# A change to a kernel

A Trainium2 kernel in Tile. Each change is traced through the code before it is run; then its result is given, and at the end why.

## The inputs

From the reference program:

~~~python
kernel_name = 'mk_macaron_d1_jaxref_r8_ac37a9'
_drawn_inputs = setup_inputs
def setup_inputs(seed: int=0):
    np.random.seed(seed)
    _w = jnp.asarray
    def _L0_attn_setup():
        import jax, jax.numpy as jnp
        import numpy as np
        D_MODEL = 128
        NUM_HEADS = 16
        D_K = D_MODEL // NUM_HEADS
        BATCH, SEQ = (2, 256)
        key = jax.random.key(seed)
        k = jax.random.split(key, 5)
        std = np.sqrt(2.0 / (D_MODEL + D_MODEL)).astype(np.float32)
        return {'x': jax.random.normal(k[0], (BATCH, SEQ, D_MODEL), dtype=jnp.float32), 'WQ': jax.random.normal(k[1], (D_MODEL, D_MODEL), dtype=jnp.float32) * std, 'WK': jax.random.normal(k[2], (D_MODEL, D_MODEL), dtype=jnp.float32) * std, 'WV': jax.random.normal(k[3], (D_MODEL, D_MODEL), dtype=jnp.float32) * std, 'WO': jax.random.normal(k[4], (D_MODEL, D_MODEL), dtype=jnp.float32) * std}
    _L0_attn_in = _L0_attn_setup()
    def _L0_ffn_setup():
        import jax, jax.numpy as jnp
        import numpy as np
        B, T, D, H, E, TOPK = (2, 256, 128, 256, 8, 2)
        key = jax.random.key(seed)
        ks = jax.random.split(key, 5)
        s_in = 1.0 / np.sqrt(D)
        s_hid = 1.0 / np.sqrt(H)
        return {'x': jax.random.normal(ks[0], (B, T, D), dtype=jnp.float32), 'gate_w': jax.random.normal(ks[1], (E, D), dtype=jnp.float32) * s_in, 'w1': jax.random.normal(ks[2], (E, H, D), dtype=jnp.float32) * s_in, 'w2': jax.random.normal(ks[3], (E, D, H), dtype=jnp.float32) * s_hid, 'w3': jax.random.normal(ks[4], (E, H, D), dtype=jnp.float32) * s_in}
    _L0_ffn_in = _L0_ffn_setup()
    _d = {'L0_attn_x': _L0_attn_in['x'], 'L0_attn_WQ': _L0_attn_in['WQ'], 'L0_attn_WK': _L0_attn_in['WK'], 'L0_attn_WV': _L0_attn_in['WV'], 'L0_attn_WO': _L0_attn_in['WO'], 'L0_ffn_gate_w': _L0_ffn_in['gate_w'], 'L0_ffn_w1': _L0_ffn_in['w1'], 'L0_ffn_w2': _L0_ffn_in['w2'], 'L0_ffn_w3': _L0_ffn_in['w3']}
    _x0 = _d['L0_attn_x']
    _d['L0_attn_x'] = jax.random.normal(jax.random.fold_in(jax.random.key(seed), 1), (16, 256, 128), dtype=_x0.dtype)
    del _x0
    return _d
def setup_inputs(seed=0):
    import zlib
    import numpy as np
    out = dict(_drawn_inputs(seed))
    spreads = {}
    factors = {}
    for name, (base, spread) in spreads.items():
        noise = np.random.default_rng([zlib.crc32(name.encode()), seed]).standard_normal(out[name].shape)
        drawn = base * np.exp(spread * noise) if base else spread * noise
        out[name] = jnp.asarray(drawn.astype(out[name].dtype))
    for name, factor in factors.items():
        out[name] = (out[name] * factor).astype(out[name].dtype)
    return out
~~~

## The kernel

This version passes the check below.

~~~python
import itertools
from contextlib import ExitStack
import concourse.bass as bass
import concourse.tile as tile
from concourse import mybir
from concourse.bass import ts
from concourse.masks import make_identity
from concourse._compat import with_exitstack
FP = mybir.dt.float32
BF = mybir.dt.bfloat16
I32 = mybir.dt.int32
AF = mybir.ActivationFunctionType
ALU = mybir.AluOpType
AX = mybir.AxisListType
PSUM = bass.MemoryType.PSUM
P = 128
NB, SEQ, D = 16, 256, 128
NH, DK = 16, 8
NE, NHID = 8, 256
NHC = NHID // P
NG = NH // 4
BLK = 512
NBLK = NB * SEQ // BLK
TPB = BLK // P
NT = NB * SEQ // P
EPS = 1e-5
NHALF = 2
HBLK = NBLK // NHALF
HT = NT // NHALF
JG = 3
NJG = 13
NJ = JG * NJG
MASKED = -1e30
@with_exitstack
def macaron_kernel(
    ctx: ExitStack,
    tc: tile.TileContext,
    x: bass.AP,
    wq: bass.AP,
    wk: bass.AP,
    wv: bass.AP,
    wo: bass.AP,
    gate_w: bass.AP,
    w1: bass.AP,
    w3: bass.AP,
    w2: bass.AP,
    out: bass.AP,
):
    nc = tc.nc
    const = ctx.enter_context(tc.tile_pool(name="const", bufs=1))
    xpool = ctx.enter_context(tc.tile_pool(name="xpool", bufs=1))
    tpool = ctx.enter_context(tc.tile_pool(name="tpool", bufs=2))
    work = ctx.enter_context(tc.tile_pool(name="work", bufs=2))
    small = ctx.enter_context(tc.tile_pool(name="small", bufs=3))
    xs = []
    for t in range(NBLK):
        xs.append(xpool.tile([P, TPB, D], FP, tag=f"x{t}", name=f"x{t}"))
    def load_x(h):
        for t in range(h * HBLK, (h + 1) * HBLK):
            nc.sync.dma_start(
                out=xs[t], in_=x[ts(t, BLK), :].rearrange("(c p) d -> p c d", p=P)
            )
    sorted_x = [tc.dram_tile([NJ * P, D], FP, name=f"sorted_x{h}") for h in range(NHALF)]
    sorted_y = [tc.dram_tile([NJ * P, D], FP, name=f"sorted_y{h}") for h in range(NHALF)]
    zeros = const.tile([P, NJG * D], FP)
    nc.vector.memset(zeros, 0.0)
    def clear(h):
        rows = sorted_x[h].rearrange("(p c) d -> p (c d)", p=P)
        for n in range(JG):
            nc.sync.dma_start(out=rows[:, ts(n, NJG * D)], in_=zeros)
    gw_sb = const.tile([D, NE], FP)
    nc.scalar.dma_start(out=gw_sb, in_=gate_w)
    load_x(0)
    clear(0)
    load_x(1)
    w13_sb = const.tile([D, NE, 2, NHID], FP)
    w2_sb = const.tile([P, NHC, NE, D], FP)
    w13_f = w13_sb.rearrange("d e w h -> d (e w h)")
    w2_f = w2_sb.rearrange("p c e d -> p (c e d)")
    for n, w in enumerate((w1, w3)):
        nc.sync.dma_start(out=w13_sb[:, :, n, :], in_=w.rearrange("d (e h) -> d e h", h=NHID))
    nc.sync.dma_start(out=w2_sb, in_=w2)
    clear(1)
    wq_sb = const.tile([D, NG, P], FP)
    wk_sb = const.tile([D, NG, P], FP)
    wv_sb = const.tile([D, D], FP)
    wo_sb = const.tile([D, D], FP)
    nc.sync.dma_start(out=wq_sb.rearrange("d g c -> d (g c)"), in_=wq)
    nc.sync.dma_start(out=wk_sb.rearrange("d g c -> d (g c)"), in_=wk)
    nc.sync.dma_start(out=wv_sb, in_=wv)
    nc.sync.dma_start(out=wo_sb, in_=wo)
    ident = const.tile([P, P], FP)
    make_identity(nc, ident)
    ident_b = const.tile([P, P], BF)
    nc.vector.tensor_copy(ident_b, ident)
    mask_f = const.tile([P, P], FP)
    nc.gpsimd.memset(mask_f, 0.0)
    nc.gpsimd.affine_select(
        out=mask_f,
        in_=mask_f,
        compare_op=ALU.is_ge,
        fill=MASKED,
        base=0,
        pattern=[[-1, P]],
        channel_multiplier=1,
    )
    mask_two = const.tile([P, 2, P], BF)
    for i in range(2):
        nc.vector.tensor_copy(mask_two[:, i, :], mask_f)
    mask_qk = mask_two.rearrange("p i c -> p (i c)")
    k_bias = const.tile([P, 1], FP)
    nc.vector.tensor_reduce(k_bias, ident[:, DK::32], AX.X, ALU.add, negate=True)
    neg_half = const.tile([P, TPB], FP)
    nc.gpsimd.memset(neg_half, -0.5)
    rank = const.tile([P, HT, NE], FP)
    for e in range(NE):
        nc.gpsimd.memset(rank[:, :, e], float(NE - e))
    ones_b = const.tile([P, P], BF)
    nc.vector.memset(ones_b, 1.0)
    before_f = const.tile([P, P], FP)
    nc.gpsimd.memset(before_f, 1.0)
    nc.gpsimd.affine_select(
        out=before_f,
        in_=before_f,
        compare_op=ALU.is_gt,
        fill=0.0,
        base=0,
        pattern=[[1, P]],
        channel_multiplier=-1,
    )
    before_b = const.tile([P, P], BF)
    nc.vector.tensor_copy(before_b, before_f)
    zero8 = const.tile([P, NE], FP)
    nc.vector.memset(zero8, 0.0)
    scans = []
    for i in range(2):
        sc = const.tile([P, NE + HT, NE], FP, tag=f"scan{i}", name=f"scan{i}")
        nc.vector.memset(sc, 0.0)
        scans.append(sc)
    jgrid_i = const.tile([1, NJG * 4, NE], I32)
    nc.gpsimd.iota(
        jgrid_i, pattern=[[JG, NJG], [1, 4], [0, NE]], base=0, channel_multiplier=0
    )
    jgrid = const.tile([1, NJG * 4, NE], FP)
    nc.vector.tensor_copy(jgrid, jgrid_i)
    logits = const.tile([P, NT, NE], FP)
    def moments(t):
        xt = xs[t]
        st = small.tile([P, TPB, 6], FP, tag="bnst", name="st")
        mv = small.tile([P, TPB, 2], FP, tag="bnmv", name="mv")
        for c in range(TPB):
            nc.vector.bn_stats(st[:, c, :], xt[:, c, :])
            nc.vector.bn_aggr(mv[:, c, :], st[:, c, :])
        ve = small.tile([P, TPB], FP, tag="ve", name="ve")
        nc.vector.tensor_scalar(ve, mv[:, :, 1], EPS, None, ALU.add)
        rstd = small.tile([P, TPB], FP, tag="rstd", name="rstd")
        nc.gpsimd.tensor_tensor(rstd, ve, neg_half, ALU.pow)
        return mv, rstd
    def normed_by(t, mv, rstd):
        xn = xpool.tile([P, TPB, D], FP, tag=f"xn{t}", name=f"xn{t}")
        for c in range(TPB):
            nc.vector.tensor_scalar(
                xn[:, c, :],
                xs[t][:, c, :],
                mv[:, c, 0:1],
                rstd[:, c : c + 1],
                ALU.subtract,
                ALU.mult,
            )
        return xn
    def norm(t):
        return normed_by(t, *moments(t))
    def transposed(t, xn, ps):
        pt = ps.tile([P, BLK], FP, tag="misc", name="pt")
        for c in range(TPB):
            nc.tensor.transpose(pt[:, ts(c, P)], xn[:, c, :], ident)
        xnT = tpool.tile([D, BLK], FP, tag=f"xnT{t % 2}", name=f"xnT{t}")
        nc.scalar.copy(xnT, pt)
        return xnT
    def gate_logits(t, xnT, ps):
        pl = ps.tile([P, TPB, NE], FP, tag="misc", name="pl")
        for c in range(TPB):
            nc.tensor.matmul(
                out=pl[:, c, :], lhsT=xnT[:, ts(c, P)], rhs=gw_sb, start=True, stop=True
            )
        nc.vector.tensor_copy(logits[:, ts(t, TPB), :], pl)
    def route(h, ps):
        full = [P, HT, NE]
        lg = logits[:, ts(h, HT), :]
        def new(name, shape=full, dt=FP, bufs=2):
            return work.tile(shape, dt, tag=f"g_{name}", name=name, bufs=bufs)
        def over(v):
            return v.unsqueeze(2).to_broadcast(full)
        def first_max(v, n):
            m = new(f"m{n}", [P, HT])
            nc.vector.tensor_reduce(m, v, AX.X, ALU.max)
            r = new(f"r{n}")
            nc.vector.tensor_tensor(r, v, over(m), ALU.is_equal)
            nc.vector.tensor_tensor(r, r, rank, ALU.mult)
            rm = new(f"rm{n}", [P, HT])
            nc.vector.tensor_reduce(rm, r, AX.X, ALU.max)
            hot = new(f"hot{n}")
            nc.vector.tensor_tensor(hot, r, over(rm), ALU.is_equal)
            return m, hot
        m1, hot1 = first_max(lg, 1)
        rest = new("rest")
        nc.vector.scalar_tensor_tensor(rest, hot1, -3.0e38, lg, ALU.mult, ALU.add)
        m2, hot2 = first_max(rest, 2)
        both = new("both", full, BF)
        nc.vector.tensor_tensor(both, hot1, hot2, ALU.add)
        bf = both.rearrange("p t e -> p (t e)")
        pc = ps.tile([P, HT, NE], FP, tag="misc", name="pc")
        nc.tensor.matmul(
            out=pc.rearrange("p t e -> p (t e)"), lhsT=ones_b, rhs=bf, start=True, stop=True
        )
        pos = ps.tile([P, HT, NE], FP, tag="misc", name="pos")
        nc.tensor.matmul(
            out=pos.rearrange("p t e -> p (t e)"), lhsT=before_b, rhs=bf, start=True, stop=True
        )
        src = scans[0]
        nc.vector.tensor_copy(src[:, NE:, :], pc)
        for n in range(4):
            dst = scans[(n + 1) % 2]
            s = 1 << n
            nc.vector.tensor_tensor(
                dst[:, NE:, :], src[:, NE:, :], src[:, NE - s : NE - s + HT, :], ALU.add
            )
            src = dst
        count = src[:, NE + HT - 1, :]
        ci = new("ci", [P, NE], I32)
        nc.vector.tensor_scalar(ci, count, float(P - 1), None, ALU.add)
        nc.vector.tensor_scalar(ci, ci, 7, None, ALU.arith_shift_right)
        nt = new("nt", [P, NE])
        nc.vector.tensor_copy(nt, ci)
        upto = new("upto", [P, NE])
        nc.vector.tensor_tensor_scan(upto, nt, zero8, 0.0, ALU.add, ALU.add)
        base = new("base", [P, NE])
        nc.vector.tensor_tensor(base, upto, nt, ALU.subtract)
        row = new("row")
        nc.vector.scalar_tensor_tensor(
            row,
            base.unsqueeze(1).to_broadcast(full),
            float(P),
            src[:, NE - 1 : NE - 1 + HT, :],
            ALU.mult,
            ALU.add,
        )
        nc.vector.tensor_tensor(row, row, pos, ALU.add)
        rows = new("rows", [P, 2, HT])
        pick = new("pick")
        for n, hot in enumerate((hot1, hot2)):
            nc.vector.tensor_tensor(pick, hot, row, ALU.mult)
            nc.vector.tensor_reduce(rows[:, n, :], pick, AX.X, ALU.add)
        rowi = new("rowi", [P, 2, HT], I32)
        nc.vector.tensor_copy(rowi, rows)
        past = new("past", [1, NJG * 4, NE])
        nc.vector.tensor_tensor(
            past, jgrid, upto[0:1, :].unsqueeze(1).to_broadcast([1, NJG * 4, NE]), ALU.is_ge
        )
        ej = new("ej", [1, NJG * 4])
        nc.vector.tensor_reduce(ej, past, AX.X, ALU.add)
        eji = new("eji", [1, NJG * 4], I32)
        nc.vector.tensor_scalar(eji, ej, float(NE - 1), None, ALU.min)
        d = new("d", [P, HT])
        nc.vector.tensor_tensor(d, m2, m1, ALU.subtract)
        ex = new("ex", [P, HT])
        nc.scalar.activation(ex, d, AF.Exp)
        den = new("den", [P, HT])
        nc.vector.tensor_scalar(den, ex, 2.0, 2.0, ALU.mult, ALU.add)
        c = new("c", [P, 2, HT])
        nc.vector.reciprocal(c[:, 0, :], den)
        nc.vector.tensor_tensor(c[:, 1, :], ex, c[:, 0, :], ALU.mult)
        return rowi, eji, c
    def scatter(h, xns, rowi):
        key = f"scatter{h}{groups[h]}"
        groups[h] += 1
        for t in range(HT):
            for n in range(2):
                i = nc.gpsimd.indirect_dma_start(
                    out=sorted_x[h],
                    out_offset=bass.IndirectOffsetOnAxis(ap=rowi[:, n, t : t + 1], axis=0),
                    in_=xns[t // TPB][:, t % TPB, :],
                    in_offset=None,
                )
                apart(i, key)
                yield
    groups = [0] * NHALF
    def apart(i, key):
        tc.declare_no_dep(i.ins, group=key, reason="rows of their own")
        tc.add_to_no_dep_group(key, i.ins)
    def experts(h, eji, ps_x, ps_h, ps_t, ps_y):
        loaded, xTs, hs, gs, gTs, es = {}, {}, {}, {}, {}, {}
        ys = {}
        def load(g):
            xg = work.tile([P, JG, D], FP, tag="xg", name="xg", bufs=3)
            nc.sync.dma_start(
                out=xg, in_=sorted_x[h][ts(g, JG * P), :].rearrange("(c p) d -> p c d", p=P)
            )
            loaded[g] = xg
        def turn(g):
            px = ps_x.tile([P, JG, P], FP, tag="x", name="px")
            xg = loaded.pop(g)
            for c in range(JG):
                nc.tensor.transpose(px[:, c, :], xg[:, c, :], ident)
            xT = work.tile([D, JG, P], FP, tag="xgT", name="xgT", bufs=2)
            nc.scalar.copy(xT, px)
            xTs[g] = xT
            _, es[g] = nc.values_load_multi_w_load_instructions(
                eji[0:1, 4 * g : 4 * g + JG],
                engines=[mybir.EngineType.PE],
                min_val=0,
                max_val=NE - 1,
                skip_runtime_bounds_check_because="the values are held within the experts",
            )
        def hidden(j):
            g, c = divmod(j, JG)
            ph = ps_h.tile([P, 2, NHID], FP, tag="h", name="ph")
            nc.tensor.matmul(
                out=ph.rearrange("p w h -> p (w h)"),
                lhsT=xTs[g][:, c, :],
                rhs=w13_f[:, bass.ds(es[g][c] * (2 * NHID), 2 * NHID)],
                start=True,
                stop=True,
            )
            gt = work.tile([P, NHID], FP, tag="gt", name="gt", bufs=3)
            nc.scalar.activation(gt, ph[:, 0, :], AF.Silu)
            nc.vector.tensor_tensor(gt, gt, ph[:, 1, :], ALU.mult)
            gs[j] = gt
        def flip(j):
            pt = ps_t.tile([P, NHC, P], FP, tag="t", name="pgt")
            gt = gs.pop(j)
            for hc in range(NHC):
                nc.tensor.transpose(pt[:, hc, :], gt[:, ts(hc, P)], ident)
            gT = work.tile([P, NHC, P], FP, tag="gT", name="gT", bufs=3)
            nc.vector.tensor_copy(gT, pt)
            gTs[j] = gT
            return gT
        def project(j):
            g, c = divmod(j, JG)
            if c == 0:
                ys[g] = ps_y.tile([P, JG, D], FP, tag="y", name="py")
            gT = gTs.pop(j)
            for hc in range(NHC):
                nc.tensor.matmul(
                    out=ys[g][:, c, :],
                    lhsT=gT[:, hc, :],
                    rhs=w2_f[:, bass.ds(es[g][c] * D + hc * (NE * D), D)],
                    start=(hc == 0),
                    stop=(hc == NHC - 1),
                )
            if c == JG - 1:
                yg = work.tile([P, JG, D], FP, tag="yg", name="yg", bufs=3)
                nc.scalar.copy(yg, ys.pop(g))
                nc.sync.dma_start(
                    out=sorted_y[h][ts(g, JG * P), :].rearrange("(c p) d -> p c d", p=P), in_=yg
                )
        load(0)
        load(1)
        turn(0)
        for j in range(NJ + 2):
            if j < NJ:
                hidden(j)
                if j % JG == 0:
                    g = j // JG
                    if g + 2 < NJG:
                        load(g + 2)
                    if g + 1 < NJG:
                        turn(g + 1)
            gT = flip(j - 1) if 0 <= j - 1 < NJ else None
            if 0 <= j - 2:
                project(j - 2)
            yield gT
    def combine(h, rowi, c, after_block):
        late = []
        def add():
            t, n, yt = late.pop(0)
            b, k = divmod(t, TPB)
            xt = xs[h * HBLK + b]
            nc.vector.scalar_tensor_tensor(
                xt[:, k, :], yt, c[:, n, t : t + 1], xt[:, k, :], ALU.mult, ALU.add
            )
            if k == TPB - 1 and n == 1:
                after_block(h * HBLK + b)
        for t in range(HT):
            for n in range(2):
                yt = work.tile([P, D], FP, tag="yt", name="yt", bufs=8)
                nc.gpsimd.indirect_dma_start(
                    out=yt,
                    out_offset=None,
                    in_=sorted_y[h],
                    in_offset=bass.IndirectOffsetOnAxis(ap=rowi[:, n, t : t + 1], axis=0),
                )
                late.append((t, n, yt))
                if len(late) > 4:
                    add()
                yield
        while late:
            add()
    tick = const.tile([P, 1], FP)
    def step_after(result, transfers):
        nc.gpsimd.tensor_copy(tick, result)
        next(transfers, None)
    def ffn(routes, beside, between=lambda: None):
        with (
            tc.tile_pool(name="ps_x", bufs=2, space=PSUM) as ps_x,
            tc.tile_pool(name="ps_h", bufs=2, space=PSUM) as ps_h,
            tc.tile_pool(name="ps_t", bufs=2, space=PSUM) as ps_t,
            tc.tile_pool(name="ps_y", bufs=2, space=PSUM) as ps_y,
        ):
            for h, (_, eji, _) in enumerate(routes):
                with tc.manual_schedule(engines={mybir.EngineType.PE, mybir.EngineType.Pool}):
                    for j, gT in enumerate(experts(h, eji, ps_x, ps_h, ps_t, ps_y)):
                        if gT is not None:
                            step_after(gT[:, 0, 0:1], beside[h])
                        if h == 0 and j == 4:
                            between()
                for _ in beside[h]:
                    pass
    def attention(transfers):
        with (
            tc.tile_pool(name="ps_s", bufs=1, space=PSUM) as ps_s,
            tc.tile_pool(name="ps_o", bufs=1, space=PSUM) as ps_o,
            tc.tile_pool(name="ps_m", bufs=3, space=PSUM) as ps_m,
        ):
            NP = NH // 2
            normed, xns, routes = {}, [], []
            qps, kps, qms = {}, {}, {}
            moves = [transfers]
            def project(b):
                if b % 2 == 0:
                    xn = norm(b // 2)
                    yield
                    normed[b // 2] = transposed(b // 2, xn, ps_m)
                    yield
                xT = normed[b // 2][:, ts(b % 2, SEQ)]
                va = vaugs[b % 3]
                pv = ps_m.tile([P, 2, D], FP, tag="misc", name="pv")
                for kt in range(2):
                    nc.tensor.matmul(
                        out=pv[:, kt, :], lhsT=xT[:, ts(kt, P)], rhs=wv_sb, start=True, stop=True
                    )
                va6 = va.rearrange("p k (j m i) c -> p (k j) m i c", j=2, m=2)
                pv6 = pv.rearrange("p k (j m i c) -> p (k j) m i c", j=2, m=2, i=4)
                for m in range(2):
                    nc.scalar.copy(va6[:, :, m, :, 16 * m : 16 * m + DK], pv6[:, :, m, :, :])
                yield
                qp = qps[b] = work.tile([P, NG, SEQ], FP, tag="qp", name="qp", bufs=3)
                kp = kps[b] = work.tile([P, NG, SEQ], FP, tag="kp", name="kp", bufs=3)
                for jj in range(NG // 2):
                    for w_sb, to in ((wq_sb, qp), (wk_sb, kp)):
                        pp = ps_m.tile([P, 2, SEQ], FP, tag="misc", name="pp")
                        for i in range(2):
                            nc.tensor.matmul(
                                out=pp[:, i, :],
                                lhsT=w_sb[:, 2 * jj + i, :],
                                rhs=xT,
                                start=True,
                                stop=True,
                            )
                        if to is qp:
                            nc.scalar.copy(to[:, ts(jj, 2), :], pp)
                        else:
                            nc.scalar.activation(to[:, ts(jj, 2), :], pp, AF.Identity, bias=k_bias)
                        yield
            def first_scores(b, p, s):
                j, i0 = p // 2, 2 * (p % 2)
                qp, kp = qps[b], kps[b]
                for to, q, k in ((slice(0, 256), 1, slice(0, 256)), (slice(256, 384), 0, slice(0, 128))):
                    for u in range(2):
                        r = slice(32 * (i0 + u), 32 * (i0 + u) + 32)
                        nc.tensor.matmul(
                            out=s[:, u, to],
                            lhsT=qp[r, j, ts(q, P)],
                            rhs=kp[r, j, k],
                            start=(q == 1),
                            stop=False,
                        )
                    yield
            def second_scores(b, p, s):
                j, i0 = p // 2, 2 * (p % 2)
                qm, kp = qms[b], kps[b]
                for to, k, q in ((slice(0, 128), 1, slice(128, 256)), (slice(128, 384), 0, slice(0, 256))):
                    for u in range(2):
                        r = slice(32 * (i0 + u), 32 * (i0 + u) + 32)
                        nc.tensor.matmul(
                            out=s[:, u, to],
                            lhsT=kp[r, j, ts(k, P)],
                            rhs=qm[r, j, q],
                            start=True,
                            stop=True,
                        )
                    yield
            def maxima(b, p, s):
                j, i0 = p // 2, 2 * (p % 2)
                for u in range(2):
                    nc.tensor.matmul(
                        out=s[:, u, 128:384], lhsT=ident_b, rhs=mask_qk, start=False, stop=True
                    )
                m = mpads[b % 2]
                for q, cols in ((1, slice(0, 256)), (0, slice(256, 384))):
                    nc.vector.tensor_reduce(
                        m[:, q, j, i0 : i0 + 2, DK], s[:, :, cols], AX.X, ALU.max
                    )
            def weights(s):
                pT = work.tile([P, 2, 384], FP, tag="pT", name="pT", bufs=5)
                nc.scalar.activation(pT, s[:, :, 0:384], AF.Exp, scale=DK**-0.5)
                for u in range(2):
                    nc.gpsimd.affine_select(
                        out=pT[:, u, 0:256].rearrange("p (n q) -> p n q", q=P),
                        in_=pT[:, u, 0:256].rearrange("p (n q) -> p n q", q=P),
                        compare_op=ALU.is_ge,
                        fill=0.0,
                        base=0,
                        pattern=[[0, 2], [1, P]],
                        channel_multiplier=-1,
                    )
                next(moves[0], None)
                return pT
            def scores(b, p):
                s2 = ps_s.tile([P, 2, 512], FP, tag="w", name="sw") if b >= 0 else None
                s1 = ps_s.tile([P, 2, 512], FP, tag="m", name="sm") if b + 1 < NB else None
                one = first_scores(b + 1, p ^ 1, s1) if s1 is not None else iter(())
                two = second_scores(b, p, s2) if s2 is not None else iter(())
                for _ in range(2):
                    next(one, None)
                    next(two, None)
                if s1 is not None:
                    maxima(b + 1, p ^ 1, s1)
                return weights(s2) if s2 is not None else None
            def fold(b, jj):
                m = mpads[b % 2]
                if jj == 0:
                    qms[b] = work.tile([P, NG, SEQ], FP, tag="qm", name="qm")
                pm = ps_m.tile([P, 2, SEQ], FP, tag="misc", name="pm")
                for i in range(2):
                    for q in range(2):
                        nc.tensor.transpose(
                            pm[:, i, ts(q, P)],
                            m[:, q, 2 * jj + i, :, :].rearrange("p i c -> p (i c)"),
                            ident,
                        )
                nc.vector.tensor_tensor(
                    qms[b][:, ts(jj, 2), :], qps[b][:, ts(jj, 2), :], pm, ALU.add
                )
            def values(b, j, pTs, o):
                va = vaugs[b % 3]
                for kt, at, q in ((0, slice(128, 384), slice(0, 256)), (1, slice(0, 128), slice(128, 256))):
                    for i in range(4):
                        nc.tensor.matmul(
                            out=o[32 * i : 32 * i + 32, j // 2, q],
                            lhsT=va[:, kt, 4 * j + i, :],
                            rhs=pTs[i // 2][:, i % 2, at],
                            start=(j % 2 == 0 and kt == 0),
                            stop=(j % 2 == 1 and kt == 1),
                        )
            def finish(b, o):
                oT = work.tile([P, 2, SEQ], FP, tag="oT", name="oT")
                nc.scalar.copy(oT, o)
                yield
                pq = ps_m.tile([P, 2, 2, P], FP, tag="misc", name="pq")
                for q in range(2):
                    for jj in range(2):
                        nc.tensor.transpose(pq[:, q, jj, :], oT[:, jj, ts(q, P)], ident)
                heads = pq.rearrange("p q j (i m c) -> p (q j) i m c", i=4, m=2)
                rc = small.tile([P, 4, 4, 2], FP, tag="rc", name="rc")
                nc.vector.reciprocal(rc, heads[:, :, :, :, DK])
                on = work.tile([P, 2, D], FP, tag="on", name="on")
                on6 = on.rearrange("p q (j m i c) -> p (q j) m i c", j=2, m=2, i=4)
                for m in range(2):
                    nc.vector.tensor_tensor(
                        on6[:, :, m, :, :],
                        heads[:, :, :, m, 0:DK],
                        rc[:, :, :, m].unsqueeze(3).to_broadcast([P, 4, 4, DK]),
                        ALU.mult,
                    )
                yield
                pt = ps_m.tile([D, SEQ], FP, tag="misc", name="pt_o")
                for q in range(2):
                    nc.tensor.transpose(pt[:, ts(q, P)], on[:, q, :], ident)
                onT = work.tile([D, SEQ], FP, tag="onT", name="onT")
                nc.scalar.copy(onT, pt)
                yield
                po = ps_m.tile([P, 2, D], FP, tag="misc", name="po")
                for q in range(2):
                    nc.tensor.matmul(
                        out=po[:, q, :], lhsT=onT[:, ts(q, P)], rhs=wo_sb, start=True, stop=True
                    )
                xb = xs[b // 2][:, ts(b % 2, 2), :]
                nc.vector.tensor_tensor(xb, xb, po, ALU.add)
                if b % 2:
                    t = b // 2
                    xn = norm(t)
                    yield
                    yield
                    xnT = transposed(t, xn, ps_m)
                    yield
                    gate_logits(t, xnT, ps_m)
                    xns.append(xn)
                    if t % HBLK == HBLK - 1:
                        yield
                        h = t // HBLK
                        routes.append(route(h, ps_m))
                        moves[0] = itertools.chain(
                            moves[0], scatter(h, xns[h * HBLK :], routes[h][0])
                        )
            for b in range(2):
                for _ in project(b):
                    pass
            for p in range(NP):
                scores(-1, p)
            fold(0, 0)
            before, late, last = None, iter(()), None
            for b in range(NB):
                coming = project(b + 2) if b + 2 < NB else iter(())
                o = None
                pTs = []
                for p in range(NP):
                    pTs.append(scores(b, p))
                    if p == 0 and last is not None:
                        values(b - 1, NG - 1, *last)
                        late = finish(b - 1, last[1])
                    next(coming, None)
                    if p == 1:
                        fold(b, 1)
                    if p == 5 and b + 1 < NB:
                        fold(b + 1, 0)
                    next(late, None)
                    if p and p % 2 == 0:
                        if o is None:
                            o = ps_o.tile([P, 2, SEQ], FP, tag="o", name="o")
                        values(b, p // 2 - 1, pTs[p - 2 : p], o)
                for _ in coming:
                    pass
                last = (pTs[NP - 2 :], o)
            values(NB - 1, NG - 1, *last)
            late = itertools.chain(late, finish(NB - 1, last[1]))
            for _ in late:
                pass
            return routes, moves[0]
    routes, moves = [], []
    with (
        tc.tile_pool(name="ps_first", bufs=4, space=PSUM) as ps,
        tc.manual_schedule(
            engines={
                mybir.EngineType.PE,
                mybir.EngineType.DVE,
                mybir.EngineType.Activation,
            }
        ),
    ):
        for h in range(NHALF):
            blocks = range(h * HBLK, (h + 1) * HBLK)
            xns, xnTs = [], []
            at = moments(blocks[0])
            for t in blocks:
                following = moments(t + 1) if t + 1 in blocks else None
                xns.append(normed_by(t, *at))
                xnTs.append(transposed(t, xns[-1], ps))
                if t > blocks[0]:
                    gate_logits(t - 1, xnTs[-2], ps)
                at = following
                if h == 1:
                    for _ in range(2 * HT // HBLK):
                        next(moves[0], None)
            gate_logits(blocks[-1], xnTs[-1], ps)
            routes.append(route(h, ps))
            moves.append(scatter(h, xns, routes[h][0]))
    mpads, vaugs = [], []
    def prepare():
        for i in range(2):
            mp = const.tile([P, 2, NG, 4, 32], FP, tag=f"mpad{i}", name=f"mpad{i}")
            nc.gpsimd.memset(mp, 0.0)
            mpads.append(mp)
        for i in range(3):
            va = const.tile([P, 2, NH, 32], FP, tag=f"vaug{i}", name=f"vaug{i}")
            nc.gpsimd.memset(va, 0.0)
            va6 = va.rearrange("p k (j m i) c -> p (k j) m i c", j=2, m=2)
            for m in range(2):
                nc.gpsimd.memset(va6[:, :, m, :, 16 * m + DK], 1.0)
            vaugs.append(va)
    def back(h, routes, after_block):
        return combine(h, routes[h][0], routes[h][2], after_block)
    def store(t):
        nc.sync.dma_start(
            out=out[ts(t, BLK), :].rearrange("(c p) d -> p c d", p=P), in_=xs[t]
        )
    none = lambda t: None
    ffn(routes, (moves[1], back(0, routes, none)), prepare)
    with tc.manual_schedule(engines={mybir.EngineType.PE, mybir.EngineType.Pool}):
        routes, left = attention(back(1, routes, none))
    ffn(routes, (left, back(0, routes, store)))
    for _ in back(1, routes, store):
        pass
def kernel(**inputs):
    import numpy as np
    import concourse.bacc as bacc
    from concourse.bass_utils import run_bass_kernel_spmd
    def given(name):
        return np.asarray(inputs[f"L0_{name}"])
    def heads(w):
        padded = np.zeros((D, NH, 32), w.dtype)
        padded[:, :, :DK] = w.reshape(D, NH, DK)
        return padded.reshape(D, NH * 32)
    laid = {
        "x": given("attn_x").reshape(NB * SEQ, D),
        "wq": heads(given("attn_WQ")),
        "wk": heads(given("attn_WK")),
        "wv": given("attn_WV"),
        "wo": given("attn_WO"),
        "gate_w": given("ffn_gate_w").T,
        "w1": given("ffn_w1").transpose(2, 0, 1).reshape(D, NE * NHID),
        "w3": given("ffn_w3").transpose(2, 0, 1).reshape(D, NE * NHID),
        "w2": given("ffn_w2").transpose(2, 0, 1).reshape(NHC, P, NE, D).transpose(1, 0, 2, 3),
    }
    nc = bacc.Bacc("TRN2", target_bir_lowering=False, num_devices=1)
    arrays, args = {}, []
    for name, a in laid.items():
        a = np.ascontiguousarray(a)
        arrays[f"in_{name}"] = a
        args.append(
            nc.dram_tensor(f"in_{name}", a.shape, mybir.dt.from_np(a.dtype), kind="ExternalInput").ap()
        )
    args.append(nc.dram_tensor("out_y", (NB * SEQ, D), FP, kind="ExternalOutput").ap())
    with tile.TileContext(nc) as tc:
        macaron_kernel(tc, *args)
    r = run_bass_kernel_spmd(nc, [arrays], core_ids=[0])
    return r.results[0]["out_y"].reshape(NB, SEQ, D)
~~~

## The check

Each version is built for the chip and then run in the instruction-level simulator with its race detector on. The run must end, and the outputs must be finite and agree with the reference within bounds. A version can fail by a data race, a semaphore race, a deadlock, NaN or inf, wrong values, a read of memory that it has not written, or a refusal by the build. The simulator fills memory that was never written with NaN and refuses most reads of bytes that still belong to an earlier tile. Tile gives a tile its slot at its first write; tiles of one tag take their slots in the order in which the code first writes them, while other ready work may be reordered; a deadlock over slots is found when the kernel is built. The race detector takes semaphore waits and drains, with what follows from them, as order. Queue order serves between TensorE's matmuls and transposes, except in the row-tile case below; on another engine it does not order a compute instruction's write after an earlier compute instruction's read, whatever the distance. It also counts as data races, when nothing orders them, two engines on one PSUM bank and 32-partition quadrant, reads included; two matmuls from different row tiles of one tiling mode into one bank and quadrant; and two Pool instructions in which different Q7 cores both read or both write the same 16 partitions, the cores being counted from each operand's start partition. A wait on an engine's compute instruction covers its earlier compute instructions. Most reads of SBUF or PSUM bytes last written under another tensor's name are refused, padding included.

## Change 1, to the kernel above

~~~diff
--- before.py
+++ after.py
@@ -145,10 +145,20 @@
     nc.vector.tensor_copy(jgrid, jgrid_i)
     logits = const.tile([P, NT, NE], FP)
     def moments(t):
+        return finished(moments_in_steps(t))
+    def finished(steps):
+        while True:
+            try:
+                next(steps)
+            except StopIteration as e:
+                return e.value
+    def moments_in_steps(t):
         xt = xs[t]
         st = small.tile([P, TPB, 6], FP, tag="bnst", name="st")
         mv = small.tile([P, TPB, 2], FP, tag="bnmv", name="mv")
         for c in range(TPB):
+            if c == TPB // 2:
+                yield
             nc.vector.bn_stats(st[:, c, :], xt[:, c, :])
             nc.vector.bn_aggr(mv[:, c, :], st[:, c, :])
         ve = small.tile([P, TPB], FP, tag="ve", name="ve")
@@ -168,8 +178,10 @@
                 ALU.mult,
             )
         return xn
-    def norm(t):
-        return normed_by(t, *moments(t))
+    def norm_in_steps(t):
+        mv, rstd = yield from moments_in_steps(t)
+        yield
+        return normed_by(t, mv, rstd)
     def transposed(t, xn, ps):
         pt = ps.tile([P, BLK], FP, tag="misc", name="pt")
         for c in range(TPB):
@@ -185,6 +197,8 @@
             )
         nc.vector.tensor_copy(logits[:, ts(t, TPB), :], pl)
     def route(h, ps):
+        return finished(route_in_steps(h, ps))
+    def route_in_steps(h, ps):
         full = [P, HT, NE]
         lg = logits[:, ts(h, HT), :]
         def new(name, shape=full, dt=FP, bufs=2):
@@ -203,9 +217,11 @@
             nc.vector.tensor_tensor(hot, r, over(rm), ALU.is_equal)
             return m, hot
         m1, hot1 = first_max(lg, 1)
+        yield
         rest = new("rest")
         nc.vector.scalar_tensor_tensor(rest, hot1, -3.0e38, lg, ALU.mult, ALU.add)
         m2, hot2 = first_max(rest, 2)
+        yield
         both = new("both", full, BF)
         nc.vector.tensor_tensor(both, hot1, hot2, ALU.add)
         bf = both.rearrange("p t e -> p (t e)")
@@ -217,6 +233,7 @@
         nc.tensor.matmul(
             out=pos.rearrange("p t e -> p (t e)"), lhsT=before_b, rhs=bf, start=True, stop=True
         )
+        yield
         src = scans[0]
         nc.vector.tensor_copy(src[:, NE:, :], pc)
         for n in range(4):
@@ -226,6 +243,7 @@
                 dst[:, NE:, :], src[:, NE:, :], src[:, NE - s : NE - s + HT, :], ALU.add
             )
             src = dst
+        yield
         count = src[:, NE + HT - 1, :]
         ci = new("ci", [P, NE], I32)
         nc.vector.tensor_scalar(ci, count, float(P - 1), None, ALU.add)
@@ -246,6 +264,7 @@
             ALU.add,
         )
         nc.vector.tensor_tensor(row, row, pos, ALU.add)
+        yield
         rows = new("rows", [P, 2, HT])
         pick = new("pick")
         for n, hot in enumerate((hot1, hot2)):
@@ -253,6 +272,7 @@
             nc.vector.tensor_reduce(rows[:, n, :], pick, AX.X, ALU.add)
         rowi = new("rowi", [P, 2, HT], I32)
         nc.vector.tensor_copy(rowi, rows)
+        yield
         past = new("past", [1, NJG * 4, NE])
         nc.vector.tensor_tensor(
             past, jgrid, upto[0:1, :].unsqueeze(1).to_broadcast([1, NJG * 4, NE]), ALU.is_ge
@@ -423,14 +443,15 @@
             tc.tile_pool(name="ps_m", bufs=3, space=PSUM) as ps_m,
         ):
             NP = NH // 2
-            normed, xns, routes = {}, [], []
+            normed, ahead, xns, routes = {}, {}, [], []
             qps, kps, qms = {}, {}, {}
             moves = [transfers]
+            def ready(t):
+                ahead[t] = yield from norm_in_steps(t)
+                yield
             def project(b):
                 if b % 2 == 0:
-                    xn = norm(b // 2)
-                    yield
-                    normed[b // 2] = transposed(b // 2, xn, ps_m)
+                    normed[b // 2] = transposed(b // 2, ahead[b // 2], ps_m)
                     yield
                 xT = normed[b // 2][:, ts(b % 2, SEQ)]
                 va = vaugs[b % 3]
@@ -589,8 +610,8 @@
                 nc.vector.tensor_tensor(xb, xb, po, ALU.add)
                 if b % 2:
                     t = b // 2
-                    xn = norm(t)
                     yield
+                    xn = yield from norm_in_steps(t)
                     yield
                     xnT = transposed(t, xn, ps_m)
                     yield
@@ -599,26 +620,29 @@
                     if t % HBLK == HBLK - 1:
                         yield
                         h = t // HBLK
-                        routes.append(route(h, ps_m))
+                        routes.append((yield from route_in_steps(h, ps_m)))
                         moves[0] = itertools.chain(
                             moves[0], scatter(h, xns[h * HBLK :], routes[h][0])
                         )
+            finished(ready(0))
             for b in range(2):
-                for _ in project(b):
-                    pass
+                finished(project(b))
+            finished(ready(1))
             for p in range(NP):
                 scores(-1, p)
             fold(0, 0)
             before, late, last = None, iter(()), None
             for b in range(NB):
                 coming = project(b + 2) if b + 2 < NB else iter(())
+                if b % 2 and b + 3 < NB:
+                    coming = itertools.chain(coming, ready((b + 3) // 2))
                 o = None
                 pTs = []
                 for p in range(NP):
                     pTs.append(scores(b, p))
                     if p == 0 and last is not None:
                         values(b - 1, NG - 1, *last)
-                        late = finish(b - 1, last[1])
+                        late = itertools.chain(late, finish(b - 1, last[1]))
                     next(coming, None)
                     if p == 1:
                         fold(b, 1)
@@ -686,7 +710,14 @@
         )
     none = lambda t: None
     ffn(routes, (moves[1], back(0, routes, none)), prepare)
-    with tc.manual_schedule(engines={mybir.EngineType.PE, mybir.EngineType.Pool}):
+    with tc.manual_schedule(
+        engines={
+            mybir.EngineType.PE,
+            mybir.EngineType.Pool,
+            mybir.EngineType.DVE,
+            mybir.EngineType.Activation,
+        }
+    ):
         routes, left = attention(back(1, routes, none))
     ffn(routes, (left, back(0, routes, store)))
     for _ in back(1, routes, store):
~~~

### Trace

1. The diff, hunk by hunk.
 - `moments` becomes `finished(moments_in_steps(t))`, with one `yield` at `c == TPB // 2`. It touches tags `bnst`, `bnmv`, `ve`, `rstd` (3 slots each).
 - `norm` becomes `norm_in_steps`, with a second pause before `normed_by`. It touches tag `xn{t}` (1 slot).
 - `route` becomes `route_in_steps` with six pauses. Its tiles are the `g_*` tags (2 slots) and `pc`, `pos` in the caller's `misc`.
 - In `attention`, new `ahead` and `ready(t)`; `project` reads `ahead[b // 2]`.
 - `finish` pauses after the residual add, inside the norm, and inside routing.
 - The driver runs `finished(ready(0))`, `finished(project(b))`, `finished(ready(1))`, and appends `ready((b + 3) // 2)` to `coming`.
 - `late` is chained instead of replaced.
 - `manual_schedule` around `attention` gains DVE and Activation.

2. `finished` and the first stage. `finished(steps)` drains a generator and hands back `e.value`. `moments` still returns `(mv, rstd)`, and `route` still returns `rowi, eji, c`. The first stage emits the same instructions in the same order as before, so nothing changes there.

3. Is `ahead[t]` always set before `project` reads it? `ready(0)` is drained before `project(0)`, and `ready(1)` before the main loop, whose b=0 runs `project(2)`. At b=1, `coming` is `project(3)` followed by `ready(2)`, drained by `for _ in coming: pass`. `project(4)` then starts at b=2 and reads `ahead[2]`. At b=11, `ready(7)` serves `project(14)` at b=12; at b=13, `b + 3 < NB` is false. The key exists every time. `ready(t)` also precedes `finish(2t)`'s residual add into `xs[t]`: `ready(2)` ends in b=1, while `finish(4)` starts in b=5. The norm therefore sees the old x, as intended.

4. `pc` and `pos` across pauses. `ps_m` has three `misc` slots. After the matmul step, both are live and one slot remains for `pp` and `pm`. Each of those is written and read before the next `misc` tile in code order, and `pc` is released one step later. Slots come from a free pool, so one free slot suffices. No certain blockage here.

5. Length of `finish`, counted in calls of `next`. For even b there are four segments: `oT` copy, division, `onT`, `po` with residual. For odd b the pauses are: (1) `oT`, (2) `on`, (3) `onT`, (4) residual, (5) mid moments, (6) before `normed_by`, (7) after it, (8) after `transposed`. The ninth call does `gate_logits` and ends, unless `t % HBLK == HBLK - 1`. In that case the pauses go on: (9) after `gate_logits`, (10) `m1`, (11) `m2`, (12) matmuls, (13) scan, (14) row, (15) `rowi`, and the sixteenth call ends. The main loop gives only eight `next(late, None)` calls per b.

6. An ordinary odd block, b=1. `finish(1)` is made at iteration 2, p=0, and uses p=0..7 for pauses 1 to 8. At iteration 3, p=0, `late = itertools.chain(late, finish(b - 1, last[1]))` appends `finish(2)`. The call at p=0 runs `gate_logits`, exhausts `finish(1)`, and falls through into `finish(2)` up to its `oT` copy. So the read of block 2's `o` is emitted at p=0, before iteration 3's new `o` at p=2. This closes. `finish(2)` is finished at p=3, so no backlog builds up.

7. The half-end block, b=7 (t=3, HBLK=4). `finish(6)` ends at iteration 7, p=3, so `late` is empty when `finish(7)` is made at iteration 8, p=0. Iteration 8 takes pauses 1 to 8. At iteration 9, p=0, `values(8, NG - 1, *last)` completes block 8's `o`, and `finish(8)` is queued behind the rest of `finish(7)`. The calls then give: p=0 pause 9, p=1 pause 10, p=2 pause 11, p=3 pause 12, p=4 pause 13, p=5 pause 14, p=6 pause 15, p=7 the end. Only at p=7 does the chain fall into `finish(8)` and emit `nc.scalar.copy(oT, o)`.

8. What needs that copy earlier? `ps_o` is `bufs=1`, tag `o`, one 2 KiB bank. At iteration 9, p=2, `o is None` holds, so `o = ps_o.tile(...)` is made and `values(9, 0, ...)` writes it. This first write needs the slot of block 8's `o`, which is released only after all its accessors, the copy of step 7 included. Could another slot serve? `ps_s` holds two tags of two banks, `ps_m` three banks, `ps_o` one: eight in all, and tag `o` has one slot in any case.

9. Can the copy be moved ahead on its own? It depends only on `values(8, 3)`, so a free scheduler could hoist it. The last hunk lists `mybir.EngineType.Activation`, so ScalarE keeps the written order. Between p=2's `values` and p=7's copy it has `nc.scalar.activation(pT, s[:, :, 0:384], AF.Exp, ...)` for p=3 to 7. The one at p=3 reads `s2`, written by PE in `second_scores(9, 3, s2)`. PE is also held to written order, and those matmuls stand after `values(9, 0)`. The cycle is: `values(9, 0)` waits for the release of `o(8)`; the release waits for the `oT` copy; the copy stands behind the p=3 exponential; the exponential waits for p=3 scores; the scores stand behind `values(9, 0)`. Nothing breaks it.

10. Remaining places, briefly. DVE order adds another hold: p=3's `maxima(10, 2, s1)` also waits for PE. For even b outside the half ends, the first `oT` copy is always at p=0, so iteration 9 is the first place. The tail `late = itertools.chain(late, finish(NB - 1, last[1]))` drains fully, so `routes` gets both entries. Dropped steps would have been a wrong-value risk, but the chain keeps them all.

11. Weighing. The cycle over the single `o` slot at b=9 is fixed by the written order of PE and Activation and does not depend on timing. Slot deadlocks are found when the kernel is built, so it is met before any numeric fault. The `misc` slots of step 4 look survivable and would come later. The forecast is a deadlock over tag `o` of `ps_o`, reported at the build.

Verdict before the run: it deadlocks (chance of passing: 4 in 100).

### Result

The version deadlocked.

~~~text
DeadlockException: Deadlock detected!
Tile o_5215 (needed by I-5216, InstMatmult from kernel.py::570) is waiting for a slot of tag 'o' (without tag= or offset=, a tile's tag is its name) of pool 'ps_o' (bufs=1); all of that tag's slots are held by o_4942.
If the tiles on a line above must be live at the same time, raise bufs= for their tag or give some of them another tag.
  line 755, in kernel: with tile.TileContext(nc) as tc:
~~~

## Trying a fix

Steps 7 to 9 already found this fault: `o_5215` is block 9's `o`, first written by the matmul I-5216 at line 570, and the holder `o_4942` is block 8's, whose `oT` copy is queued behind routing. The repair tried here writes that copy before `values(9, 0)`.

~~~diff
--- before.py
+++ after.py
@@ -579,4 +579,5 @@
                 nc.scalar.copy(oT, o)
                 yield
+                yield
                 pq = ps_m.tile([P, 2, 2, P], FP, tag="misc", name="pq")
                 for q in range(2):
@@ -643,5 +644,7 @@
                     if p == 0 and last is not None:
                         values(b - 1, NG - 1, *last)
-                        late = itertools.chain(late, finish(b - 1, last[1]))
+                        following = finish(b - 1, last[1])
+                        next(following)
+                        late = itertools.chain(late, following)
                     next(coming, None)
                     if p == 1:
~~~

Every `oT` copy now stands at p=0, before the next `o` at p=2; the second pause keeps the rest of `finish` on its former calls. Tag `oT` has two slots: block 9's copy precedes the transposes of block 8's at iteration 10, p=0, so two are live, never three. The backlog ends at iteration 11, p=5. The risk left is `misc` while `pc` and `pos` leave one slot, untested because the deadlock came first; written order lets it turn over. Chance of passing: 85 in 100.

The patched version passed the check.

The run confirms that the patch gets past the build; no simulator check objected either, and the patched version was not run on a chip. It cures the fault and gives up no part of the change, only the copy's later place behind `next(coming, None)`. The second `yield` was not tested alone. "Every `oT` copy now stands at p=0" is false: block 15's stands in the tail, where no later `o` follows. The message prints no block numbers, so block 9's and block 8's are readings from the trace.

## Why change 1 failed

The deciding rule, that a tag with `bufs=1` passes its one slot on only after the old tile's last reader, comes from the code and the message. In the passing kernel `late = finish(...)` started a new generator at each p=0, so its copy came before the new `o` at p=2, and Activation was not held to written order.

On a chip. The build stops while the instructions are being ordered, so no program exists and nothing reaches a chip.

The trace in hindsight. The forecast of the verdict was right, by the right cause. Steps 5, 7, 8 and 9 decided it; recounted, the eight calls, the sixteen calls, the p=7 copy and the p=2 request all hold.

Step 10 is false where it says "For even b outside the half ends, the first `oT` copy is always at p=0". With the backlog from iteration 9, `finish(9)` and `finish(10)` shift too, and block 10's copy falls at p=2 of iteration 11, just before the `values` there. The failing build does not get that far, so the verdict stands.

Step 4 left the `misc` slots as surviving on one free slot, and step 11 as "look survivable"; the patched version keeps those pauses and builds, which settles it there. The runs showed no second fault.

To carry over. When a generator that frees a `bufs=1` tile is chained behind a longer one, count the `next` calls for the longest case and see whether the freeing read is still written before the tag's next first write. If it is not, look on engines held to written order for work ahead of that read which waits, directly or through other engines, for that first write; such work closes the deadlock.
